# A change to a kernel

A Trainium2 kernel in raw Bass. Each change is traced through the code before it is run; then its result is given, and at the end why.

## The inputs

From the reference program:

~~~python
kernel_name = 'mk_adj_preln_d2_adj_r2_c76716'
_drawn_inputs = setup_inputs
def setup_inputs(seed: int=0):
    np.random.seed(seed)
    _w = jnp.asarray
    def _rec_inputs():
        import jax
        import jax.numpy as jnp
        _gk = jax.random.key(seed)
        x = -0.000929 + 1 * jax.random.normal(jax.random.fold_in(_gk, 1), (4096, 128), jnp.float32)
        _a = jax.random.bernoulli(jax.random.fold_in(_gk, 2), 0.00195312, (4096, 4096))
        _a = jnp.logical_or(_a, jnp.swapaxes(_a, -1, -2))
        _a = jnp.logical_or(_a, jnp.eye(4096, dtype=bool))
        adj = _a.astype(jnp.int32)
        return (x, adj)
    x, adj = _rec_inputs()
    def _L0_gnn_setup():
        import jax, jax.numpy as jnp
        import numpy as np
        from jax import lax
        N = 4096
        D = 128
        CHUNK = 128
        key = jax.random.key(seed)
        k1, k2 = jax.random.split(key)
        x = jax.random.normal(k1, (N, D), dtype=jnp.float32)
        adj = jax.random.randint(k2, (N, N), 0, 2, dtype=jnp.int32)
        return {'x': x, 'adj': adj}
    _L0_gnn_all = _L0_gnn_setup()
    _L0_gnn_in = {k: v for k, v in _L0_gnn_all.items() if k in ()}
    del _L0_gnn_all
    def _L1_gnn_setup():
        import jax, jax.numpy as jnp
        import numpy as np
        N = 4096
        D_IN = 128
        D_OUT = 128
        ALPHA = 0.2
        NEG = -9000000000000000.0
        key = jax.random.key(seed)
        k1, k2, k3, k4 = jax.random.split(key, 4)
        input = jax.random.normal(k1, (N, D_IN), dtype=jnp.float32)
        adj = jax.random.randint(k2, (N, N), 0, 2, dtype=jnp.int32)
        lim_w = 1.414 * np.sqrt(6.0 / (D_IN + D_OUT))
        W = jax.random.uniform(k3, (D_IN, D_OUT), jnp.float32, -lim_w, lim_w)
        lim_a = 1.414 * np.sqrt(6.0 / (2 * D_OUT + 1))
        a = jax.random.uniform(k4, (2 * D_OUT, 1), jnp.float32, -lim_a, lim_a)
        return {'input': input, 'adj': adj, 'W': W, 'a': a}
    _L1_gnn_all = _L1_gnn_setup()
    _L1_gnn_in = {k: v for k, v in _L1_gnn_all.items() if k in ('W', 'a')}
    del _L1_gnn_all
    return {'x': x, 'adj': adj, 'L1_gnn_W': _L1_gnn_in['W'], 'L1_gnn_a': _L1_gnn_in['a']}
def setup_inputs(seed=0):
    import zlib
    import numpy as np
    out = dict(_drawn_inputs(seed))
    spreads = {}
    factors = {}
    for name, (base, spread) in spreads.items():
        noise = np.random.default_rng([zlib.crc32(name.encode()), seed]).standard_normal(out[name].shape)
        drawn = base * np.exp(spread * noise) if base else spread * noise
        out[name] = jnp.asarray(drawn.astype(out[name].dtype))
    for name, factor in factors.items():
        out[name] = (out[name] * factor).astype(out[name].dtype)
    return out
~~~

## The kernel

This version passes the check below. Parts that the changes do not touch are left out, as marked.

~~~python
import concourse.bass as bass
from concourse import mybir
from contextlib import ExitStack
F32, F16, BF16, I32 = mybir.dt.float32, mybir.dt.float16, mybir.dt.bfloat16, mybir.dt.int32
ALU, ACT, AX = mybir.AluOpType, mybir.ActivationFunctionType, mybir.AxisListType
P = 128
N = 4096
D = 128
C = N // P
TI = 512
TILES = N // TI
ROWS = TI // P
PAIR = 2
STEPS = C // PAIR
UNIT = 4
UNITS = STEPS // UNIT
UCOLS = UNIT * PAIR * P
W = PAIR * TI
MARK = 1024.0
HSCALE = 4096.0
QUAD = 4
SUBSETS = 1 << QUAD
GROUPS = C // QUAD
WORDS = GROUPS * P
SLOTS = 8
MID = 64.5
EPS = 1e-5
FAR = 2.0 ** 93
ALPHA = 0.2
def gnn_two_layers(nc, x, adj, w, a, out):
    ctx = ExitStack()
    with ctx:
        def sb(name, shape, dt, at=None):
            return (at or ctx).enter_context(nc.sbuf_tensor(name, shape, dt))
        ident_b = sb("ident_b", [P, P], BF16)
        ident32 = sb("ident32", [P, P], F32)
        order_w = sb("order_w", [P, P], F16)
        best = sb("best", [P, N], F32)
        left = sb("left", [P, C, D], F32)
        x_rows = x.rearrange("(c p) d -> p c d", p=P)
        out_rows = out.rearrange("(c p) d -> p c d", p=P)
        absent_rows = nc.dram_tensor("absent_rows", (N, N), BF16).ap()
        subset_max = nc.dram_tensor("subset_max", (SUBSETS * WORDS, D), F32).ap()
        with ExitStack() as layer0:
            h_hi = sb("h_hi", [P, C, D], F16, layer0)
            h_lo = sb("h_lo", [P, C, D], F16, layer0)
            hs = sb("hs", [P, C, D], F32, layer0)
            bit_w = sb("bit_w", [P, QUAD, P], F16, layer0)
            word = sb("word", [P, ROWS, P], F32, layer0)
            prepare(nc, x_rows, hs, h_hi, h_lo, ident_b, ident32, order_w, bit_w, word)
            neighbour_max(nc, adj, absent_rows, subset_max, hs, h_hi, h_lo, ident_b, ident32, order_w, bit_w, word, best, left)
        with ExitStack() as layer1:
            x1 = sb("x1", [P, C, D], F32, layer1)
            wh = sb("wh", [P, C, D + 1], F32, layer1)
            score_t = sb("score_t", [P, N], F32, layer1)
            score_s = sb("score_s", [P, C], F32, layer1)
            project(nc, x_rows, w, a, ident32, best, left, x1, wh, score_t, score_s)
            attend(nc, absent_rows, out_rows, ident32, x1, wh, score_t, score_s)
def wait_apart(eng, sem, value, passed):
    eng.wait_ge(sem, value)
    eng.sem_inc(passed, 1)
def prepare(nc, x_rows, hs, h_hi, h_lo, ident_b, ident32, order_w, bit_w, word):
    ctx = ExitStack()
    with ctx:
        xs = ctx.enter_context(nc.sbuf_tensor("xs", [P, C, D], F32))
        diff_i = ctx.enter_context(nc.sbuf_tensor("diff_i", [P, P], I32))
        diff = ctx.enter_context(nc.sbuf_tensor("diff", [P, P], F32))
        word_i = ctx.enter_context(nc.sbuf_tensor("word_i", [P, ROWS, P], I32))
        stats = ctx.enter_context(nc.sbuf_tensor("ln1_stats", [P, C, 6], F32))
        mom = ctx.enter_context(nc.sbuf_tensor("ln1_mom", [P, C, 2], F32))
        std = ctx.enter_context(nc.sbuf_tensor("ln1_std", [P, C], F32))
        rstd = ctx.enter_context(nc.sbuf_tensor("ln1_rstd", [P, C], F32))
        eps = ctx.enter_context(nc.sbuf_tensor("ln1_eps", [P, 1], F32))
        sem = lambda name: ctx.enter_context(nc.semaphore(name))
        x_in = [sem(f"x_in{i}") for i in range(4)]
        iotas, consts, var_ready, std_ready, step = sem("iotas"), sem("consts"), sem("var_ready"), sem("std_ready"), sem("ln1_step")
        hs_ready, hi_ready = sem("hs_ready"), sem("hi_ready")
        G = C // 4
        with nc.Block() as block:
            @block.sync
            def _(sp):
                for i in range(4):
                    sp.dma_start(xs[:, i * G:(i + 1) * G, :], x_rows[:, i * G:(i + 1) * G, :]).then_inc(x_in[i], 16)
            @block.gpsimd
            def _(pool):
                pool.iota(diff_i[:, :], pattern=[[1, P]], base=0, channel_multiplier=-1).then_inc(iotas, 1)
                pool.iota(word_i[:, :, :], pattern=[[0, ROWS], [GROUPS, P]], base=0, channel_multiplier=0).then_inc(iotas, 1)
            @block.scalar
            def _(act):
                act.wait_ge(var_ready, 1)
                nc.scalar.activation(std[:, :], mom[:, :, 1], ACT.Sqrt, bias=eps[:, :]).then_inc(std_ready, 1)
                act.wait_ge(hs_ready, 1)
                nc.scalar.activation(h_hi[:, :, :], hs[:, :, :], ACT.Copy).then_inc(hi_ready, 1)
# ... lines 94 to 96 left out
                def link(ins):
                    n[0] += 1
                    ins.then_inc(step, 1)
                    dve.wait_ge(step, n[0])
# ... lines 101 to 134 left out
def neighbour_max(nc, adj, absent_rows, subset_max, hs, h_hi, h_lo, ident_b, ident32, order_w, bit_w, word, best, left):
    ctx = ExitStack()
    with ctx:
        sb = lambda name, shape, dt: ctx.enter_context(nc.sbuf_tensor(name, shape, dt))
        ps = lambda name, shape, dt: ctx.enter_context(nc.psum_tensor(name, shape, dt))
        sem = lambda name: ctx.enter_context(nc.semaphore(name))
        ALL = TILES * STEPS
        LOADS = TILES * UNITS
        NG = 3
        LAG = 10
        RESTS = 6
# ... lines 146 to 155 left out
        entry = sb("entry", [P, C, SLOTS], I32)
        found = sb("found", [P, NG, SLOTS, D], F32)
# ... lines 158 to 160 left out
        ones = sb("ones0", [P, P], F32)
# ... lines 162 to 170 left out
        mask_ready, flipped, edge_ready, ordered = sem("mask_ready"), sem("flipped"), sem("edge_ready"), sem("ordered")
# ... lines 172 to 174 left out
        topped, entry_ready, halved, reduced = sem("topped"), sem("entry_ready"), sem("halved"), sem("reduced")
        gathered = [sem(f"gathered{i}") for i in range(NG)]
        joined, cleared = sem("subset_joined"), sem("subset_cleared")
        saved = [sem(f"saved{i}") for i in range(4)]
        saved_one = sem("saved_one")
# ... lines 180 to 183 left out
        CHAINS = ((3, 1, 2), (7, 3, 4), (15, 7, 8), (11, 3, 8), (5, 1, 4), (13, 5, 8), (6, 2, 4), (14, 6, 8), (9, 1, 8), (10, 2, 8), (12, 4, 8))
        SINGLES = {1: 0, 2: 1, 4: 2, 8: 3}
# ... lines 186 to 190 left out
        with nc.Block() as block:
            @block.sync
            def _(sp):
# ... lines 194 to 208 left out
                for i in range(2):
                    sp.wait_ge(kept[i], 16 * (LOADS // 2))
                sp.wait_ge(flag_ready, 1)
                redo = sp.value_load(flag[0:1, 0:1], min_val=0, max_val=1)
                with sp.If(redo > 0):
# ... lines 214 to 220 left out
            def _(pool):
# ... lines 222 to 231 left out
                for i in range(4):
                    pool.wait_ge(saved[i], 48)
                for n in range(C):
                    pool.wait_ge(entry_ready, n + 1)
                    if n >= NG:
                        pool.wait_ge(reduced, n - NG + 1)
# ... lines 238 to 355 left out
            def _(dve):
                V = nc.vector
                def join(i):
                    m, part, bit = CHAINS[i]
                    if i >= 4:
                        dve.wait_ge(saved[i % 4], 16 * (i // 4))
                    if i:
                        dve.wait_ge(joined, i)
                    V.tensor_tensor(spare(i % 4), many_of(part), one_of(SINGLES[bit]), ALU.max).then_inc(joined, 1)
# ... lines 365 to 444 left out
                dve.wait_ge(topped, C + 1)
                V.tensor_scalar(over[:, 1:2], over[:, 0:1], float(WORDS), None, ALU.is_ge).then_inc(over_ready, 1)
                for n in range((ALL - 1 - STEPS - 2 - LAG) // QUAD + 1, C):
                    for i in range(3):
# ... lines 449 to 475 left out
def project(nc, x_rows, w, a, ident32, best, left, x1, wh, score_t, score_s):
    ctx = ExitStack()
    with ctx:
        sb = lambda name, shape, dt: ctx.enter_context(nc.sbuf_tensor(name, shape, dt))
        ps = lambda name, shape, dt: ctx.enter_context(nc.psum_tensor(name, shape, dt))
        sem = lambda name: ctx.enter_context(nc.semaphore(name))
        h = sb("h1", [P, C, D], F32)
        h_t = sb("h1_t", [P, N], F32)
        w_sb = sb("w_sb", [P, D], F32)
        w_t = sb("w_t", [P, D], F32)
        a12 = sb("a12", [P, 2], F32)
        a_wide = sb("a_wide", [P, D + 1], F32)
        wa = sb("wa", [P, D + 1], F32)
        ones = sb("ones", [P, D], F32)
        stats, mom = sb("ln2_stats", [P, C, 6], F32), sb("ln2_mom", [P, C, 2], F32)
        std, rstd, eps = sb("ln2_std", [P, C], F32), sb("ln2_rstd", [P, C], F32), sb("ln2_eps", [P, 1], F32)
        RINGB = 7
        banks = [ps(f"bank{i}", [P, 512], F32) for i in range(RINGB)]
        small_ps = ps("small_ps", [P, 512], F32)
        wt_ps, wa_ps, s_ps = small_ps[:, 0:D], small_ps[:, D:2 * D + 1], small_ps[:, 3 * D:3 * D + C]
        HALVES = 2
        GR = C // 4
        GH, CH = GR // HALVES, C // HALVES
        x_in, w_in = [sem(f"x1_in{i}") for i in range(HALVES)], sem("w_in")
        put = sem("put")
        took = sem("took")
        small_put, small_took = sem("small_put"), sem("small_took")
        joined = sem("joined_max")
        x1_made, eps_made, wide_made, mom_made, std_made, h_made, step = (sem(n) for n in (
            "x1_made", "eps_made", "wide_made", "mom_made", "std_made", "h_made", "ln2_step"))
        group = lambda t, g: t[:, g * 512:(g + 1) * 512]
        with nc.Block() as block:
            @block.sync
            def _(sp):
                sp.dma_start(w_sb[:, :], w).then_inc(w_in, 16)
                sp.dma_start(a12[:, 0:1], a[0:D, :]).then_inc(w_in, 16)
                sp.dma_start(a12[:, 1:2], a[D:2 * D, :]).then_inc(w_in, 16)
                for i in range(HALVES):
                    sp.dma_start(x1[:, i * CH:(i + 1) * CH, :], x_rows[:, i * CH:(i + 1) * CH, :]).then_inc(x_in[i], 16)
            @block.tensor
            def _(pe):
                def bank(i):
                    before = i - RINGB
                    if 0 <= before < GR:
                        pe.wait_ge(joined, before + 1)
                    elif before >= GR:
                        pe.wait_ge(took, before - GR + 1)
                    return banks[i % RINGB]
                for g in range(GR):
                    to = bank(g)
                    for c in range(4):
                        last = nc.tensor.transpose(to[:, c * P:(c + 1) * P], best[:, (g * 4 + c) * P:(g * 4 + c + 1) * P], ident32[:, :])
                    last.then_inc(put, 1)
                    if g == 3:
                        pe.wait_ge(w_in, 48)
                        nc.tensor.transpose(wt_ps, w_sb[:, :], ident32[:, :]).then_inc(small_put, 1)
                        pe.wait_ge(small_took, 1)
                        pe.wait_ge(wide_made, 1)
                        nc.tensor.matmul(wa_ps, w_t[:, :], a_wide[:, :], start=True, stop=True).then_inc(small_put, 1)
                for g in range(GR):
                    to = bank(GR + g)
                    pe.wait_ge(h_made, g + 1)
                    for c in range(4):
                        last = nc.tensor.transpose(to[:, c * P:(c + 1) * P], h[:, g * 4 + c, :], ident32[:, :])
                    last.then_inc(put, 1)
                pe.wait_ge(small_took, 2)
                for g in range(GR):
# ... lines 543 to 545 left out
                for c in range(C):
                    last = nc.tensor.matmul(s_ps[:, c:c + 1], h_t[:, c * P:(c + 1) * P], wa[:, D:D + 1], start=True, stop=True)
                last.then_inc(small_put, 1)
                for g in range(GR):
                    to = bank(3 * GR + g)
                    for c in range(4):
                        last = nc.tensor.matmul(to[:, c * P:(c + 1) * P], h_t[:, (g * 4 + c) * P:(g * 4 + c + 1) * P], w_sb[:, :],
                                                start=True, stop=True)
                    last.then_inc(put, 1)
            @block.scalar
            def _(act):
                act.wait_ge(small_put, 1)
                nc.scalar.activation(w_t[:, :], wt_ps, ACT.Copy).then_inc(small_took, 1)
                act.wait_ge(small_put, 2)
                nc.scalar.activation(wa[:, :], wa_ps, ACT.Copy).then_inc(small_took, 1)
                act.wait_ge(eps_made, 1)
                for i in range(HALVES):
                    act.wait_ge(mom_made, i + 1)
                    nc.scalar.activation(std[:, i * CH:(i + 1) * CH], mom[:, i * CH:(i + 1) * CH, 1], ACT.Sqrt, bias=eps[:, :]).then_inc(std_made, 1)
                for i in range(3 * GR):
                    g = i % GR
                    if i == 2 * GR:
                        act.wait_ge(small_put, 3)
                        nc.scalar.activation(score_s[:, :], s_ps, ACT.Copy)
                    act.wait_ge(put, GR + i + 1)
                    src = banks[(GR + i) % RINGB][:, :]
                    if i >= 2 * GR:
                        dst, src = wh[:, g * 4:(g + 1) * 4, 0:D], src.rearrange("p (c d) -> p c d", d=D)
                    else:
                        dst = group((h_t, score_t)[i // GR], g)
                    nc.scalar.activation(dst, src, ACT.Copy).then_inc(took, 1)
            @block.vector
            def _(dve):
                n = [0]
                def link(ins):
                    n[0] += 1
                    ins.then_inc(step, 1)
                    dve.wait_ge(step, n[0])
                def moments(i):
                    dve.wait_ge(x_in[i], 16)
                    for g in range(i * GH, (i + 1) * GH):
                        dve.wait_ge(put, g + 1)
                        lg = left[:, g * 4:(g + 1) * 4, :].rearrange("p c d -> p (c d)")
                        nc.vector.tensor_tensor(lg, banks[g % RINGB][:, :], lg, ALU.max).then_inc(joined, 1)
                    for g in range(i * GH, (i + 1) * GH):
                        dve.wait_ge(joined, g + 1)
                        xg = x1[:, g * 4:(g + 1) * 4, :].rearrange("p c d -> p (c d)")
                        lg = left[:, g * 4:(g + 1) * 4, :].rearrange("p c d -> p (c d)")
                        nc.vector.scalar_tensor_tensor(out=xg, in0=lg, scalar=1.0 / HSCALE, in1=xg,
                                                       op0=ALU.mult, op1=ALU.add).then_inc(x1_made, 1)
                    dve.wait_ge(x1_made, (i + 1) * GH)
                    for c in range(i * CH, (i + 1) * CH):
                        last = nc.vector.bn_stats(stats[:, c, :], x1[:, c, :])
                    link(last)
                    for c in range(i * CH, (i + 1) * CH):
                        last = nc.vector.bn_aggr(mom[:, c, :], stats[:, c, :])
                    last.then_inc(mom_made, 1)
                def normalise(i):
                    s_, r_ = std[:, i * CH:(i + 1) * CH], rstd[:, i * CH:(i + 1) * CH]
                    dve.wait_ge(std_made, i + 1)
                    link(nc.vector.reciprocal(r_, s_))
                    link(nc.vector.tensor_tensor(s_, r_, r_, ALU.mult))
                    link(nc.vector.scalar_tensor_tensor(out=s_, in0=mom[:, i * CH:(i + 1) * CH, 1], scalar=eps[:, :], in1=s_,
                                                        op0=ALU.add, op1=ALU.mult))
                    link(nc.vector.tensor_scalar(s_, s_, -0.5, 1.5, ALU.mult, ALU.add))
                    link(nc.vector.tensor_tensor(r_, r_, s_, ALU.mult))
                    for g in range(i * GH, (i + 1) * GH):
                        for c in range(g * 4, g * 4 + 4):
                            last = nc.vector.tensor_scalar(h[:, c, :], x1[:, c, :], mom[:, c, 0:1], rstd[:, c:c + 1], ALU.subtract, ALU.mult)
                        link(last)
                        hg = h[:, g * 4:(g + 1) * 4, :]
                        nc.vector.tensor_scalar(hg, hg, 0.0, None, ALU.max).then_inc(h_made, 1)
                nc.vector.memset(eps[:, :], EPS).then_inc(eps_made, 1)
                nc.vector.memset(wh[:, :, D:D + 1], 1.0)
                link(nc.vector.memset(ones[:, :], 1.0))
                dve.wait_ge(w_in, 48)
                nc.vector.tensor_copy(a_wide[:, D:D + 1], a12[:, 0:1])
                nc.vector.tensor_scalar(a_wide[:, 0:D], ones[:, :], a12[:, 1:2], None, ALU.mult).then_inc(wide_made, 1)
                for i in range(HALVES):
                    moments(i)
                    normalise(i)
def attend(nc, absent_rows, out_rows, ident32, x1, wh, score_t, score_s):
    ctx = ExitStack()
    with ctx:
        sb = lambda name, shape, dt: ctx.enter_context(nc.sbuf_tensor(name, shape, dt))
        ps = lambda name, shape, dt: ctx.enter_context(nc.psum_tensor(name, shape, dt))
        sem = lambda name: ctx.enter_context(nc.semaphore(name))
        RING = 4
        GONE = 3
        HALF = N // 2
        GW = 1024
        GB = GW // P
        GROUPS = N // GW
        TURNS = 3
        BATCH = 4
        BATCHES = C // BATCH
        y = sb("y", [P, RING, N], F32)
# ... lines 643 to 647 left out
        shift = sb("shift", [P, RING], F32)
        rden = sb("rden", [P, 2], F32)
        att = sb("att", [P, 2, BATCH, D], F32)
        low = sb("low", [P, 2, BATCH, D], F32)
        turn_ps = [ps(f"turn_ps{i}", [P, GW], F32) for i in range(TURNS)]
# ... lines 653 to 656 left out
        rden_made, normed = sem("rden_made"), sem("normed")
        low_made, low_exp, kept_made, joined, finished = sem("low_made"), sem("low_exp"), sem("kept_made"), sem("joined"), sem("finished")
        stored = [sem(f"stored{i}") for i in range(2)]
        half = lambda t, r, i: t[:, r, i * HALF:(i + 1) * HALF]
        with nc.Block() as block:
            @block.sync
            def _(sp):
                for r in range(C):
                    if r >= GONE:
                        sp.wait_ge(scored, r - GONE + 1)
                    sp.dma_start(gone[:, r % GONE, :], absent_rows[r * P:(r + 1) * P, :]).then_inc(gone_in[r % GONE], 16)
            @block.vector
            def _(dve):
                def lean(r):
                    if r >= RING:
                        dve.wait_ge(turned_g, (r - RING + 1) * GROUPS)
                    nc.vector.scalar_tensor_tensor(out=y[:, r % RING, :], in0=slope_t[:, :], scalar=slope_s[:, r:r + 1],
                                                   in1=score_t[:, :], op0=ALU.max, op1=ALU.add).then_inc(leaned, 1)
# ... lines 675 to 697 left out
                for i in range(2):
                    nc.vector.tensor_scalar(slope_t[:, i * HALF:(i + 1) * HALF], score_t[:, i * HALF:(i + 1) * HALF], ALPHA - 1.0, None,
                                            ALU.mult).then_inc(slopes, 1)
                dve.wait_ge(slopes, 3)
                for r in range(3):
                    lean(r)
                for r in range(2):
                    score(r)
                    pivot(r)
                for r in range(C):
# ... lines 708 to 715 left out
            @block.scalar
            def _(act):
                def weigh(r, i):
                    if i == 0:
                        act.wait_ge(shifted, r + 1)
                    nc.scalar.activation(half(y, r % RING, i), half(y, r % RING, i), ACT.Exp, bias=shift[:, r % RING:r % RING + 1]).then_inc(weighed, 1)
                def move(n):
                    act.wait_ge(turned_g, n + 1)
                    if n >= TURNS:
                        act.wait_ge(mixed, n - TURNS + 1)
                    nc.scalar.activation(turned[:, n % TURNS, :], turn_ps[n % TURNS][:, :], ACT.Copy).then_inc(moved, 1)
                def exp_low(o):
                    act.wait_ge(low_made, o + 1)
                    nc.scalar.activation(low[:, o % 2, :, :], low[:, o % 2, :, :], ACT.Exp).then_inc(low_exp, 1)
                for i in range(2):
                    weigh(0, i)
                for r in range(C):
                    for g in range(GROUPS):
                        if g % 2 == 0 and r + 1 < C:
                            weigh(r + 1, g // 2)
                        move(r * GROUPS + g)
                    if r >= 5 and (r - 5) % BATCH == 0:
                        exp_low((r - 5) // BATCH)
                exp_low(BATCHES - 1)
            @block.tensor
            def _(pe):
# ... lines 742 to 759 left out
                for n in range(2):
# ... lines 761 to 766 left out
            def _(pool):
                def cut(o):
# ... lines 769 to 778 left out
                    pool.wait_ge(finished, o + 1)
                    nc.gpsimd.dma_start(out_rows[:, o * BATCH:(o + 1) * BATCH, :], low[:, o % 2, :, :]).then_inc(stored[o % 2], 16)
                for o in range(BATCHES):
                    cut(o)
                for i in range(2):
                    pool.wait_ge(stored[i], 16 * (BATCHES // 2))
def kernel(x, adj, L1_gnn_W, L1_gnn_a):
# ... lines 786 to 790 left out
    for name, arr in (("x", x), ("adj", adj), ("w", L1_gnn_W), ("a", L1_gnn_a)):
        arr = np.ascontiguousarray(arr)
        arrays[name] = arr
        args.append(nc.dram_tensor(name, arr.shape, mybir.dt.from_np(arr.dtype), kind="ExternalInput").ap())
    out = nc.dram_tensor("out", (N, D), F32, kind="ExternalOutput").ap()
# ... lines 796 to 799 left out
~~~

## The check

Each version is built for the chip and then run in the instruction-level simulator with its race detector on. The run must end, and the outputs must be finite and agree with the reference within bounds. A version can fail by a data race, a semaphore race, a deadlock, NaN or inf, wrong values, a read of memory that it has not written, or a refusal by the build. The simulator fills memory that was never written with NaN and refuses most reads of bytes that still belong to an earlier tile.

## Change 1, to the kernel above

~~~diff
--- before.py
+++ after.py
@@ -23,6 +23,8 @@
 GROUPS = C // QUAD
 WORDS = GROUPS * P
 SLOTS = 8
+NG = 3
+LATE = 3
 MID = 64.5
 EPS = 1e-5
 FAR = 2.0 ** 93
@@ -35,31 +37,37 @@
         ident_b = sb("ident_b", [P, P], BF16)
         ident32 = sb("ident32", [P, P], F32)
         order_w = sb("order_w", [P, P], F16)
-        best = sb("best", [P, N], F32)
-        left = sb("left", [P, C, D], F32)
         x_rows = x.rearrange("(c p) d -> p c d", p=P)
         out_rows = out.rearrange("(c p) d -> p c d", p=P)
         absent_rows = nc.dram_tensor("absent_rows", (N, N), BF16).ap()
         subset_max = nc.dram_tensor("subset_max", (SUBSETS * WORDS, D), F32).ap()
-        with ExitStack() as layer0:
-            h_hi = sb("h_hi", [P, C, D], F16, layer0)
-            h_lo = sb("h_lo", [P, C, D], F16, layer0)
-            hs = sb("hs", [P, C, D], F32, layer0)
-            bit_w = sb("bit_w", [P, QUAD, P], F16, layer0)
-            word = sb("word", [P, ROWS, P], F32, layer0)
-            prepare(nc, x_rows, hs, h_hi, h_lo, ident_b, ident32, order_w, bit_w, word)
-            neighbour_max(nc, adj, absent_rows, subset_max, hs, h_hi, h_lo, ident_b, ident32, order_w, bit_w, word, best, left)
+        w_in, x1_in = ctx.enter_context(nc.semaphore("w_in")), ctx.enter_context(nc.semaphore("x1_in"))
+        w_sb = sb("w_sb", [P, D], F32)
+        a12 = sb("a12", [P, 2], F32)
+        x1 = sb("x1", [P, C, D], F32)
+        score_s = sb("score_s", [P, C], F32)
+        with ExitStack() as maxima:
+            best = sb("best", [P, N], F32, maxima)
+            left = sb("left", [P, C, D], F32, maxima)
+            entry = sb("entry", [P, C, SLOTS], I32, maxima)
+            found = sb("found", [P, NG, SLOTS, D], F32, maxima)
+            with ExitStack() as layer0:
+                h_hi = sb("h_hi", [P, C, D], F16, layer0)
+                h_lo = sb("h_lo", [P, C, D], F16, layer0)
+                bit_w = sb("bit_w", [P, QUAD, P], F16, layer0)
+                word = sb("word", [P, ROWS, P], F32, layer0)
+                prepare(nc, x_rows, w, a, w_sb, a12, w_in, x1, h_hi, h_lo, ident_b, ident32, order_w, bit_w, word)
+                neighbour_max(nc, adj, x_rows, absent_rows, subset_max, x1, x1_in, h_hi, h_lo, ident_b, ident32, order_w, bit_w, word,
+                              best, left, entry, found)
+            h_t = ctx.enter_context(nc.sbuf_tensor("h1_t", [P, N], F32, side="right"))
+            score_t = ctx.enter_context(nc.sbuf_tensor("score_t", [P, N], F32, side="right"))
+            project(nc, subset_max, w_sb, a12, w_in, ident32, best, left, entry, found, x1, x1_in, h_t, score_t, score_s)
         with ExitStack() as layer1:
-            x1 = sb("x1", [P, C, D], F32, layer1)
-            wh = sb("wh", [P, C, D + 1], F32, layer1)
-            score_t = sb("score_t", [P, N], F32, layer1)
-            score_s = sb("score_s", [P, C], F32, layer1)
-            project(nc, x_rows, w, a, ident32, best, left, x1, wh, score_t, score_s)
-            attend(nc, absent_rows, out_rows, ident32, x1, wh, score_t, score_s)
+            attend(nc, absent_rows, out_rows, ident32, w_sb, h_t, x1, score_t, score_s)
 def wait_apart(eng, sem, value, passed):
     eng.wait_ge(sem, value)
     eng.sem_inc(passed, 1)
-def prepare(nc, x_rows, hs, h_hi, h_lo, ident_b, ident32, order_w, bit_w, word):
+def prepare(nc, x_rows, w, a, w_sb, a12, w_in, hs, h_hi, h_lo, ident_b, ident32, order_w, bit_w, word):
     ctx = ExitStack()
     with ctx:
         xs = ctx.enter_context(nc.sbuf_tensor("xs", [P, C, D], F32))
@@ -81,6 +89,9 @@
             def _(sp):
                 for i in range(4):
                     sp.dma_start(xs[:, i * G:(i + 1) * G, :], x_rows[:, i * G:(i + 1) * G, :]).then_inc(x_in[i], 16)
+                sp.dma_start(w_sb[:, :], w).then_inc(w_in, 16)
+                sp.dma_start(a12[:, 0:1], a[0:D, :]).then_inc(w_in, 16)
+                sp.dma_start(a12[:, 1:2], a[D:2 * D, :]).then_inc(w_in, 16)
             @block.gpsimd
             def _(pool):
                 pool.iota(diff_i[:, :], pattern=[[1, P]], base=0, channel_multiplier=-1).then_inc(iotas, 1)
@@ -132,7 +143,8 @@
                 nc.vector.sem_inc(hs_ready, 1)
                 dve.wait_ge(hi_ready, 1)
                 nc.vector.tensor_tensor(h_lo[:, :, :], hs[:, :, :], h_hi[:, :, :], ALU.subtract)
-def neighbour_max(nc, adj, absent_rows, subset_max, hs, h_hi, h_lo, ident_b, ident32, order_w, bit_w, word, best, left):
+def neighbour_max(nc, adj, x_rows, absent_rows, subset_max, hs, x1_in, h_hi, h_lo, ident_b, ident32, order_w, bit_w, word,
+                  best, left, entry, found):
     ctx = ExitStack()
     with ctx:
         sb = lambda name, shape, dt: ctx.enter_context(nc.sbuf_tensor(name, shape, dt))
@@ -140,7 +152,6 @@
         sem = lambda name: ctx.enter_context(nc.semaphore(name))
         ALL = TILES * STEPS
         LOADS = TILES * UNITS
-        NG = 3
         LAG = 10
         RESTS = 6
         stage = sb("stage", [P, 2, ROWS, UCOLS], I32)
@@ -153,8 +164,6 @@
         acc = sb("acc", [P, 2, 2, W], F32)
         keys = sb("keys", [P, 2, ROWS, WORDS], F32)
         tops = sb("tops", [P, C, SLOTS], F32)
-        entry = sb("entry", [P, C, SLOTS], I32)
-        found = sb("found", [P, NG, SLOTS, D], F32)
         neg = sb("neg", [P, 1], F32)
         far = sb("far", [P, 1], F32)
         mid = sb("mid", [P, 1], F32)
@@ -206,6 +215,10 @@
                     if n + 2 < LOADS:
                         load(n + 2)
                     keep(n)
+                    if n == UNITS * 2:
+                        sp.wait_ge(joined, len(CHAINS))
+                        sp.wait_ge(saved_one, 64)
+                        sp.dma_start(hs[:, :, :], x_rows).then_inc(x1_in, 16)
                 for i in range(2):
                     sp.wait_ge(kept[i], 16 * (LOADS // 2))
                 sp.wait_ge(flag_ready, 1)
@@ -231,7 +244,7 @@
                 pool.wait_ge(saved_one, 64)
                 for i in range(4):
                     pool.wait_ge(saved[i], 48)
-                for n in range(C):
+                for n in range(C - LATE):
                     pool.wait_ge(entry_ready, n + 1)
                     if n >= NG:
                         pool.wait_ge(reduced, n - NG + 1)
@@ -444,7 +457,7 @@
                 V.tensor_reduce(over[:, 0:1], tops[:, :, SLOTS - 1], AX.X, ALU.max).then_inc(topped, 1)
                 dve.wait_ge(topped, C + 1)
                 V.tensor_scalar(over[:, 1:2], over[:, 0:1], float(WORDS), None, ALU.is_ge).then_inc(over_ready, 1)
-                for n in range((ALL - 1 - STEPS - 2 - LAG) // QUAD + 1, C):
+                for n in range((ALL - 1 - STEPS - 2 - LAG) // QUAD + 1, C - LATE):
                     for i in range(3):
                         halve(n, i)
                 dve.wait_ge(summed, 1)
@@ -473,45 +486,41 @@
                         V.tensor_tensor(best[:, bass.ds(q * TI, TI)], best[:, bass.ds(q * TI, TI)], acc[:, 0, 0, 0:TI], ALU.max).then_inc(again_max, 1)
                         wait_apart(dve, again_max, (q + 1) * (C * (P // 2) + 3), passed_dve)
                 dve.end_ifs()
-def project(nc, x_rows, w, a, ident32, best, left, x1, wh, score_t, score_s):
+def project(nc, subset_max, w_sb, a12, w_in, ident32, best, left, entry, found, x1, x1_in, h_t, score_t, score_s):
     ctx = ExitStack()
     with ctx:
         sb = lambda name, shape, dt: ctx.enter_context(nc.sbuf_tensor(name, shape, dt))
         ps = lambda name, shape, dt: ctx.enter_context(nc.psum_tensor(name, shape, dt))
         sem = lambda name: ctx.enter_context(nc.semaphore(name))
         h = sb("h1", [P, C, D], F32)
-        h_t = sb("h1_t", [P, N], F32)
-        w_sb = sb("w_sb", [P, D], F32)
         w_t = sb("w_t", [P, D], F32)
-        a12 = sb("a12", [P, 2], F32)
         a_wide = sb("a_wide", [P, D + 1], F32)
         wa = sb("wa", [P, D + 1], F32)
         ones = sb("ones", [P, D], F32)
         stats, mom = sb("ln2_stats", [P, C, 6], F32), sb("ln2_mom", [P, C, 2], F32)
-        std, rstd, eps = sb("ln2_std", [P, C], F32), sb("ln2_rstd", [P, C], F32), sb("ln2_eps", [P, 1], F32)
+        var, rstd, shift = sb("ln2_var", [P, C], F32), sb("ln2_rstd", [P, C], F32), sb("ln2_shift", [P, C], F32)
+        square, std, eps = sb("ln2_square", [P, C], F32), sb("ln2_std", [P, C], F32), sb("ln2_eps", [P, 1], F32)
         RINGB = 7
         banks = [ps(f"bank{i}", [P, 512], F32) for i in range(RINGB)]
         small_ps = ps("small_ps", [P, 512], F32)
         wt_ps, wa_ps, s_ps = small_ps[:, 0:D], small_ps[:, D:2 * D + 1], small_ps[:, 3 * D:3 * D + C]
-        HALVES = 2
         GR = C // 4
-        GH, CH = GR // HALVES, C // HALVES
-        x_in, w_in = [sem(f"x1_in{i}") for i in range(HALVES)], sem("w_in")
-        put = sem("put")
-        took = sem("took")
+        PARTS = ((0, 4), (4, 7), (7, 8))
+        put, took = sem("put"), sem("took")
         small_put, small_took = sem("small_put"), sem("small_took")
-        joined = sem("joined_max")
-        x1_made, eps_made, wide_made, mom_made, std_made, h_made, step = (sem(n) for n in (
-            "x1_made", "eps_made", "wide_made", "mom_made", "std_made", "h_made", "ln2_step"))
+        joined, x1_made, wide_made, h_made = sem("joined"), sem("x1_made"), sem("wide_made"), sem("h_made")
+        gathered = sem("late_gathered")
+        halved, reduced = sem("late_halved"), sem("late_reduced")
+        mom_made, std_made = sem("mom_made"), sem("std_made")
+        scaled, step = sem("ln2_scaled"), sem("ln2_step")
         group = lambda t, g: t[:, g * 512:(g + 1) * 512]
         with nc.Block() as block:
-            @block.sync
-            def _(sp):
-                sp.dma_start(w_sb[:, :], w).then_inc(w_in, 16)
-                sp.dma_start(a12[:, 0:1], a[0:D, :]).then_inc(w_in, 16)
-                sp.dma_start(a12[:, 1:2], a[D:2 * D, :]).then_inc(w_in, 16)
-                for i in range(HALVES):
-                    sp.dma_start(x1[:, i * CH:(i + 1) * CH, :], x_rows[:, i * CH:(i + 1) * CH, :]).then_inc(x_in[i], 16)
+            @block.gpsimd
+            def _(pool):
+                for n in range(C - LATE, C):
+                    for s in range(SLOTS):
+                        nc.gpsimd.indirect_dma_start(found[:, n % NG, s, :], None, subset_max,
+                                                     bass.IndirectOffsetOnAxis(entry[:, n, s:s + 1], 0)).then_inc(gathered, 16)
             @block.tensor
             def _(pe):
                 def bank(i):
@@ -521,23 +530,28 @@
                     elif before >= GR:
                         pe.wait_ge(took, before - GR + 1)
                     return banks[i % RINGB]
-                for g in range(GR):
+                def rows(g):
                     to = bank(g)
                     for c in range(4):
                         last = nc.tensor.transpose(to[:, c * P:(c + 1) * P], best[:, (g * 4 + c) * P:(g * 4 + c + 1) * P], ident32[:, :])
                     last.then_inc(put, 1)
-                    if g == 3:
-                        pe.wait_ge(w_in, 48)
-                        nc.tensor.transpose(wt_ps, w_sb[:, :], ident32[:, :]).then_inc(small_put, 1)
-                        pe.wait_ge(small_took, 1)
-                        pe.wait_ge(wide_made, 1)
-                        nc.tensor.matmul(wa_ps, w_t[:, :], a_wide[:, :], start=True, stop=True).then_inc(small_put, 1)
-                for g in range(GR):
+                def columns(g):
                     to = bank(GR + g)
-                    pe.wait_ge(h_made, g + 1)
+                    pe.wait_ge(h_made, (g + 1) * 4)
                     for c in range(4):
                         last = nc.tensor.transpose(to[:, c * P:(c + 1) * P], h[:, g * 4 + c, :], ident32[:, :])
                     last.then_inc(put, 1)
+                for g in range(4):
+                    rows(g)
+                pe.wait_ge(w_in, 48)
+                nc.tensor.transpose(wt_ps, w_sb[:, :], ident32[:, :]).then_inc(small_put, 1)
+                pe.wait_ge(small_took, 1)
+                pe.wait_ge(wide_made, 1)
+                nc.tensor.matmul(wa_ps, w_t[:, :], a_wide[:, :], start=True, stop=True).then_inc(small_put, 1)
+                for g in range(4, GR):
+                    rows(g)
+                for g in range(GR):
+                    columns(g)
                 pe.wait_ge(small_took, 2)
                 for g in range(GR):
                     to = bank(2 * GR + g)
@@ -546,85 +560,97 @@
                 for c in range(C):
                     last = nc.tensor.matmul(s_ps[:, c:c + 1], h_t[:, c * P:(c + 1) * P], wa[:, D:D + 1], start=True, stop=True)
                 last.then_inc(small_put, 1)
-                for g in range(GR):
-                    to = bank(3 * GR + g)
-                    for c in range(4):
-                        last = nc.tensor.matmul(to[:, c * P:(c + 1) * P], h_t[:, (g * 4 + c) * P:(g * 4 + c + 1) * P], w_sb[:, :],
-                                                start=True, stop=True)
-                    last.then_inc(put, 1)
             @block.scalar
             def _(act):
+                def move(i):
+                    g = i % GR
+                    act.wait_ge(put, GR + i + 1)
+                    nc.scalar.activation(group((h_t, score_t)[i // GR], g), banks[(GR + i) % RINGB][:, :], ACT.Copy).then_inc(took, 1)
                 act.wait_ge(small_put, 1)
                 nc.scalar.activation(w_t[:, :], wt_ps, ACT.Copy).then_inc(small_took, 1)
                 act.wait_ge(small_put, 2)
                 nc.scalar.activation(wa[:, :], wa_ps, ACT.Copy).then_inc(small_took, 1)
-                act.wait_ge(eps_made, 1)
-                for i in range(HALVES):
+                for i, (lo, hi) in enumerate(PARTS):
                     act.wait_ge(mom_made, i + 1)
-                    nc.scalar.activation(std[:, i * CH:(i + 1) * CH], mom[:, i * CH:(i + 1) * CH, 1], ACT.Sqrt, bias=eps[:, :]).then_inc(std_made, 1)
-                for i in range(3 * GR):
-                    g = i % GR
-                    if i == 2 * GR:
-                        act.wait_ge(small_put, 3)
-                        nc.scalar.activation(score_s[:, :], s_ps, ACT.Copy)
-                    act.wait_ge(put, GR + i + 1)
-                    src = banks[(GR + i) % RINGB][:, :]
-                    if i >= 2 * GR:
-                        dst, src = wh[:, g * 4:(g + 1) * 4, 0:D], src.rearrange("p (c d) -> p c d", d=D)
-                    else:
-                        dst = group((h_t, score_t)[i // GR], g)
-                    nc.scalar.activation(dst, src, ACT.Copy).then_inc(took, 1)
+                    nc.scalar.activation(std[:, lo * 4:hi * 4], mom[:, lo * 4:hi * 4, 1], ACT.Sqrt, bias=eps[:, :]).then_inc(std_made, 1)
+                    act.wait_ge(scaled, i + 1)
+                    for g in range(lo, hi):
+                        for c in range(g * 4, g * 4 + 4):
+                            nc.scalar.activation(h[:, c, :], x1[:, c, :], ACT.Relu, scale=rstd[:, c:c + 1], bias=shift[:, c:c + 1]).then_inc(h_made, 1)
+                        if g > lo:
+                            move(g - 1)
+                    move(hi - 1)
+                for g in range(GR):
+                    move(GR + g)
+                act.wait_ge(small_put, 3)
+                nc.scalar.activation(score_s[:, :], s_ps, ACT.Copy)
             @block.vector
             def _(dve):
+                V = nc.vector
                 n = [0]
                 def link(ins):
                     n[0] += 1
                     ins.then_inc(step, 1)
                     dve.wait_ge(step, n[0])
-                def moments(i):
-                    dve.wait_ge(x_in[i], 16)
-                    for g in range(i * GH, (i + 1) * GH):
-                        dve.wait_ge(put, g + 1)
-                        lg = left[:, g * 4:(g + 1) * 4, :].rearrange("p c d -> p (c d)")
-                        nc.vector.tensor_tensor(lg, banks[g % RINGB][:, :], lg, ALU.max).then_inc(joined, 1)
-                    for g in range(i * GH, (i + 1) * GH):
-                        dve.wait_ge(joined, g + 1)
-                        xg = x1[:, g * 4:(g + 1) * 4, :].rearrange("p c d -> p (c d)")
-                        lg = left[:, g * 4:(g + 1) * 4, :].rearrange("p c d -> p (c d)")
-                        nc.vector.scalar_tensor_tensor(out=xg, in0=lg, scalar=1.0 / HSCALE, in1=xg,
-                                                       op0=ALU.mult, op1=ALU.add).then_inc(x1_made, 1)
-                    dve.wait_ge(x1_made, (i + 1) * GH)
-                    for c in range(i * CH, (i + 1) * CH):
-                        last = nc.vector.bn_stats(stats[:, c, :], x1[:, c, :])
+                def halve(b, i):
+                    have, at = SLOTS >> i + 1, b - (C - LATE)
+                    if i == 0:
+                        if at == 0:
+                            dve.wait_ge(gathered, 16 * SLOTS * LATE)
+                    else:
+                        dve.wait_ge(halved, 2 * at + i)
+                    low, high = found[:, b % NG, 0:have, :], found[:, b % NG, have:2 * have, :]
+                    if have > 1:
+                        V.tensor_tensor(low, low, high, ALU.max).then_inc(halved, 1)
+                    else:
+                        V.tensor_tensor(left[:, b:b + 1, :], low, high, ALU.max).then_inc(reduced, 1)
+                def join(g):
+                    dve.wait_ge(put, g + 1)
+                    lg = left[:, g * 4:(g + 1) * 4, :].rearrange("p c d -> p (c d)")
+                    V.tensor_tensor(lg, banks[g % RINGB][:, :], lg, ALU.max).then_inc(joined, 1)
+                def add(g):
+                    dve.wait_ge(joined, g + 1)
+                    xg = x1[:, g * 4:(g + 1) * 4, :].rearrange("p c d -> p (c d)")
+                    lg = left[:, g * 4:(g + 1) * 4, :].rearrange("p c d -> p (c d)")
+                    V.scalar_tensor_tensor(out=xg, in0=lg, scalar=1.0 / HSCALE, in1=xg, op0=ALU.mult, op1=ALU.add).then_inc(x1_made, 1)
+                def moments(lo, hi):
+                    for g in range(lo, hi):
+                        join(g)
+                    for g in range(lo, hi):
+                        add(g)
+                    for g in range(lo, hi):
+                        dve.wait_ge(x1_made, g + 1)
+                        for c in range(g * 4, g * 4 + 4):
+                            last = V.bn_stats(stats[:, c, :], x1[:, c, :])
                     link(last)
-                    for c in range(i * CH, (i + 1) * CH):
-                        last = nc.vector.bn_aggr(mom[:, c, :], stats[:, c, :])
-                    last.then_inc(mom_made, 1)
-                def normalise(i):
-                    s_, r_ = std[:, i * CH:(i + 1) * CH], rstd[:, i * CH:(i + 1) * CH]
-                    dve.wait_ge(std_made, i + 1)
-                    link(nc.vector.reciprocal(r_, s_))
-                    link(nc.vector.tensor_tensor(s_, r_, r_, ALU.mult))
-                    link(nc.vector.scalar_tensor_tensor(out=s_, in0=mom[:, i * CH:(i + 1) * CH, 1], scalar=eps[:, :], in1=s_,
-                                                        op0=ALU.add, op1=ALU.mult))
-                    link(nc.vector.tensor_scalar(s_, s_, -0.5, 1.5, ALU.mult, ALU.add))
-                    link(nc.vector.tensor_tensor(r_, r_, s_, ALU.mult))
-                    for g in range(i * GH, (i + 1) * GH):
-                        for c in range(g * 4, g * 4 + 4):
-                            last = nc.vector.tensor_scalar(h[:, c, :], x1[:, c, :], mom[:, c, 0:1], rstd[:, c:c + 1], ALU.subtract, ALU.mult)
-                        link(last)
-                        hg = h[:, g * 4:(g + 1) * 4, :]
-                        nc.vector.tensor_scalar(hg, hg, 0.0, None, ALU.max).then_inc(h_made, 1)
-                nc.vector.memset(eps[:, :], EPS).then_inc(eps_made, 1)
-                nc.vector.memset(wh[:, :, D:D + 1], 1.0)
-                link(nc.vector.memset(ones[:, :], 1.0))
+                    for c in range(lo * 4, hi * 4):
+                        last = V.bn_aggr(mom[:, c, :], stats[:, c, :])
+                    link(last)
+                    V.sem_inc(mom_made, 1)
+                    cut = lambda t: t[:, lo * 4:hi * 4]
+                    mean, spread = mom[:, lo * 4:hi * 4, 0], mom[:, lo * 4:hi * 4, 1]
+                    V.tensor_scalar(cut(var), spread, EPS, None, ALU.add)
+                    dve.wait_ge(std_made, PARTS.index((lo, hi)) + 1)
+                    link(V.reciprocal(cut(rstd), cut(std)))
+                    link(V.tensor_tensor(cut(square), cut(rstd), cut(rstd), ALU.mult))
+                    link(V.tensor_tensor(cut(square), cut(square), cut(var), ALU.mult))
+                    link(V.tensor_scalar(cut(square), cut(square), -0.5, 1.5, ALU.mult, ALU.add))
+                    link(V.tensor_tensor(cut(rstd), cut(rstd), cut(square), ALU.mult))
+                    V.scalar_tensor_tensor(out=cut(shift), in0=mean, scalar=-1.0, in1=cut(rstd), op0=ALU.mult, op1=ALU.mult).then_inc(scaled, 1)
+                V.memset(eps[:, :], EPS)
+                link(V.memset(ones[:, :], 1.0))
                 dve.wait_ge(w_in, 48)
-                nc.vector.tensor_copy(a_wide[:, D:D + 1], a12[:, 0:1])
-                nc.vector.tensor_scalar(a_wide[:, 0:D], ones[:, :], a12[:, 1:2], None, ALU.mult).then_inc(wide_made, 1)
-                for i in range(HALVES):
-                    moments(i)
-                    normalise(i)
-def attend(nc, absent_rows, out_rows, ident32, x1, wh, score_t, score_s):
+                V.tensor_copy(a_wide[:, D:D + 1], a12[:, 0:1])
+                V.tensor_scalar(a_wide[:, 0:D], ones[:, :], a12[:, 1:2], None, ALU.mult).then_inc(wide_made, 1)
+                dve.wait_ge(x1_in, 16)
+                for lo, hi in PARTS:
+                    if hi == GR:
+                        for b in range(C - LATE, C):
+                            for i in range(3):
+                                halve(b, i)
+                        dve.wait_ge(reduced, LATE)
+                    moments(lo, hi)
+def attend(nc, absent_rows, out_rows, ident32, w_sb, h_t, x1, score_t, score_s):
     ctx = ExitStack()
     with ctx:
         sb = lambda name, shape, dt: ctx.enter_context(nc.sbuf_tensor(name, shape, dt))
@@ -639,6 +665,7 @@
         TURNS = 3
         BATCH = 4
         BATCHES = C // BATCH
+        wh = sb("wh", [P, C, D + 1], F32)
         y = sb("y", [P, RING, N], F32)
         gone = sb("gone", [P, GONE, N], BF16)
         turned = sb("turned", [P, TURNS, GW], F32)
@@ -657,6 +684,8 @@
         rden_made, normed = sem("rden_made"), sem("normed")
         low_made, low_exp, kept_made, joined, finished = sem("low_made"), sem("low_exp"), sem("kept_made"), sem("joined"), sem("finished")
         stored = [sem(f"stored{i}") for i in range(2)]
+        last_done = sem("last_done")
+        wh_put, wh_made, wh_ones = sem("wh_put"), sem("wh_made"), sem("wh_ones")
         half = lambda t, r, i: t[:, r, i * HALF:(i + 1) * HALF]
         with nc.Block() as block:
             @block.sync
@@ -665,6 +694,11 @@
                     if r >= GONE:
                         sp.wait_ge(scored, r - GONE + 1)
                     sp.dma_start(gone[:, r % GONE, :], absent_rows[r * P:(r + 1) * P, :]).then_inc(gone_in[r % GONE], 16)
+                o = BATCHES - 1
+                sp.wait_ge(last_done, 1)
+                sp.dma_start(out_rows[:, o * BATCH:(o + 1) * BATCH, :], low[:, o % 2, :, :]).then_inc(stored[o % 2], 16)
+                for i in range(2):
+                    sp.wait_ge(stored[i], 16 * (BATCHES // 2))
             @block.vector
             def _(dve):
                 def lean(r):
@@ -699,11 +733,12 @@
                     nc.vector.tensor_scalar(slope_t[:, i * HALF:(i + 1) * HALF], score_t[:, i * HALF:(i + 1) * HALF], ALPHA - 1.0, None,
                                             ALU.mult).then_inc(slopes, 1)
                 dve.wait_ge(slopes, 3)
-                for r in range(3):
+                for r in range(2):
                     lean(r)
-                for r in range(2):
                     score(r)
                     pivot(r)
+                nc.vector.memset(wh[:, :, D:D + 1], 1.0).then_inc(wh_ones, 1)
+                lean(2)
                 for r in range(C):
                     if r + 2 < C:
                         score(r + 2)
@@ -713,6 +748,18 @@
                     if r + 3 < C:
                         lean(r + 3)
                 norm(C - 1)
+                o = BATCHES - 1
+                al, ll = att[:, o % 2, :, :], low[:, o % 2, :, :]
+                dve.wait_ge(finished, BATCHES - 2)
+                dve.wait_ge(stored[o % 2], 16 * (o // 2))
+                dve.wait_ge(normed, C)
+                nc.vector.tensor_scalar(ll, al, 0.0, None, ALU.min).then_inc(low_made, 1)
+                nc.vector.tensor_scalar(al, al, 0.0, -1.0, ALU.max, ALU.add).then_inc(kept_made, 1)
+                dve.wait_ge(kept_made, BATCHES)
+                nc.vector.tensor_tensor(al, al, x1[:, o * BATCH:(o + 1) * BATCH, :], ALU.add).then_inc(joined, 1)
+                dve.wait_ge(joined, BATCHES)
+                dve.wait_ge(low_exp, BATCHES)
+                nc.vector.tensor_tensor(ll, ll, al, ALU.add).then_inc(last_done, 1)
             @block.scalar
             def _(act):
                 def weigh(r, i):
@@ -727,6 +774,9 @@
                 def exp_low(o):
                     act.wait_ge(low_made, o + 1)
                     nc.scalar.activation(low[:, o % 2, :, :], low[:, o % 2, :, :], ACT.Exp).then_inc(low_exp, 1)
+                for i in range(GROUPS):
+                    act.wait_ge(wh_put, i + 1)
+                    nc.scalar.activation(wh[:, i * GB:(i + 1) * GB, 0:D], turn_ps[i % TURNS][:, :].rearrange("p (c d) -> p c d", d=D), ACT.Copy).then_inc(wh_made, 1)
                 for i in range(2):
                     weigh(0, i)
                 for r in range(C):
@@ -757,6 +807,15 @@
                         last = nc.tensor.matmul(out_ps[r % 2][:, :], turned[:, n % TURNS, c * P:(c + 1) * P], wh[:, g * GB + c, :],
                                                 start=g == 0 and c == 0, stop=g == GROUPS - 1 and c == GB - 1)
                     last.then_inc(mixed, 1)
+                for i in range(GROUPS):
+                    if i >= TURNS:
+                        pe.wait_ge(wh_made, i - TURNS + 1)
+                    for c in range(GB):
+                        last = nc.tensor.matmul(turn_ps[i % TURNS][:, c * P:(c + 1) * P], h_t[:, (i * GB + c) * P:(i * GB + c + 1) * P], w_sb[:, :],
+                                                start=True, stop=True)
+                    last.then_inc(wh_put, 1)
+                pe.wait_ge(wh_made, GROUPS)
+                pe.wait_ge(wh_ones, 1)
                 for n in range(2):
                     turn(n)
                 for n in range(C * GROUPS):
@@ -778,10 +837,8 @@
                     nc.gpsimd.tensor_tensor(low[:, o % 2, :, :], low[:, o % 2, :, :], att[:, o % 2, :, :], ALU.add).then_inc(finished, 1)
                     pool.wait_ge(finished, o + 1)
                     nc.gpsimd.dma_start(out_rows[:, o * BATCH:(o + 1) * BATCH, :], low[:, o % 2, :, :]).then_inc(stored[o % 2], 16)
-                for o in range(BATCHES):
+                for o in range(BATCHES - 1):
                     cut(o)
-                for i in range(2):
-                    pool.wait_ge(stored[i], 16 * (BATCHES // 2))
 def kernel(x, adj, L1_gnn_W, L1_gnn_a):
     import numpy as np
     import concourse.bacc as bacc
~~~

### Trace

1. The diff, in order.
- Constants: `NG` and `LATE = 3` become module level.
- Top function: `w_sb`, `a12`, `x1`, `score_s`, `w_in` and `x1_in` move outward. `best`, `left`, `entry` and `found` go under `maxima`. `h_t` and `score_t` are allocated with `side="right"`. `hs` becomes `x1`.
- `prepare`: three weight DMAs on `w_in`.
- `neighbour_max`: SP reloads `hs` from `x_rows` at `n == UNITS * 2`. The gather and the tail halving stop at `C - LATE`.
- `project`: late gathers on Pool, `PARTS`, normalising on ACT, and the wh matmuls removed.
- `attend`: `wh` is made through `turn_ps`. Batch 7 moves from Pool to DVE, with the SP store and final waits. The `lean` order changes. `low_made`, `kept_made` and `joined` get a second producer.

2. Space. In `neighbour_max` the growth is `w_sb` 512, `a12` 8 and `score_s` 128 bytes; `entry` and `found` only change owner. In `attend`, `best` and `left` (32768 bytes) are gone, while `h_t` (16384) and the small weights arrive, so it shrinks. `project` holds about 120 KiB. The `neighbour_max` total includes left-out lines and cannot be formed.

3. Weights and the x reload. `w_in` receives 3 × 16 = 48, and both readers wait 48. The reload overwrites `hs` after `sp.wait_ge(joined, len(CHAINS))`, which is 11 joins, and `saved_one` 64, which is four stores. Those are the printed users of `hs`; `h_hi` and `h_lo` were finished in `prepare`. The rest of the body is partly left out, including where the joins sit. `dve.wait_ge(x1_in, 16)` precedes the first `add`. No fault shows.

4. Late gathers. n = 29, 30, 31 use slots 2, 0, 1, last used by n = 26, 27, 28, whose halving ended in the earlier block. There are 24 DMAs × 16 = 384, and DVE waits `16 * SLOTS * LATE` = 384, the full total, so partial increments cannot mislead it.
`halve`: at = 0 waits halved 1, then 2; at = 1 waits 3, then 4; at = 2 waits 5, then 6. Each is the sum of first and second steps so far. `reduced` 3 precedes `moments(7, 8)`, which reads `left` 28..31. Closed.

5. Could `project` deadlock over the banks? rows(7) takes bank 0 and waits joined 1, from part 0. columns(3) waits joined 5, which is join(4) in part 1; DVE gets there after part 0, needing only `std_made` 1. columns(6) waits joined 8, which is join(7) in part 2. DVE reaches it after part 1 with `std_made` 2, which ACT issued before move(6) waits put 15. columns(7) waits took 1. bank(16) waits took 2 and bank(23) waits took 9, so h_t is complete before the `s_ps` matmuls. put ends at 8 + 8 + 8 = 24, the last value `move(15)` waits for, granted that the left-out loop adds one per group. No cycle.

6. Operands in `project`. ACT reads `rstd` and `shift` after `scaled`. The writes of `rstd` are linked, and `shift` carries the increment. `eps` is memset ahead of the linked `ones` memset on the same engine, well before `mom_made`. `h_made` at four per group matches `(g + 1) * 4`. The Relu form, relu(rstd·x − mean·rstd), equals the old subtract, multiply and max.

7. wh in `attend`. Groups 0..3 use `turn_ps` 0, 1, 2, 0; group 3 waits wh_made 1. ACT copies 8 × 128 columns into `wh[..., 0:D]`. PE waits wh_made 4 and wh_ones 1 before `turn(0)`, so `turn_ps` is free and `wh` is whole. ACT makes these copies before `weigh(0)`, and PE's wh matmuls need nothing from weigh. Each 128-column output stays in one bank.

8. Batch 7, data. DVE uses slot 1 of `att` and `low`. `dve.wait_ge(finished, BATCHES - 2)` is 6, so cuts 0..5 are finished; cut(5) was the last user of slot 1. `stored[1]` 48 covers o = 1, 3, 5. SP then stores, and both sems reach 64. Data is safe, but cut(6) on Pool is not covered by `finished` 6.

9. Batch 7, semaphores. DVE adds one to each of `low_made`, `kept_made` and `joined`, then waits `kept_made` 8 and `joined` 8. Seven earlier increments must therefore come from cuts 0..6. `cut` is partly left out; its `finished` add on Pool and these totals place the producers there.
Can DVE's `low_made` stand in for cut(6)'s? ACT issues `exp_low(6)` at r = 29, waiting 7, before the moves of r = 30 and 31. DVE waits `normed` 32, and norm(31) needs those moves through the matmuls. So cut(6)'s low_made is in before DVE adds its own. Ordered.

10. The same question for `kept_made`. In cut(6) the low op must read `att` before the kept op overwrites it, so kept comes after low_made 7. ACT waits only for low_made, so the path through `normed` 32 says nothing of cut(6)'s kept op. `finished` 6 and `stored[1]` 48 stop at cut(5). Hence DVE's
`nc.vector.tensor_scalar(al, al, 0.0, -1.0, ALU.max, ALU.add).then_inc(kept_made, 1)`
is unordered with Pool's seventh kept increment.
With six in from cuts 0..5, the value 7 that Pool needs before its cut(6) add can come from DVE rather than Pool. Pool would then read `att[0]` before its own kept result is complete. The Trainium skill's GPSIMD page says consecutive Pool instructions are no barrier and that completion gates only what waits on the semaphore.

11. `joined` has the same shape. DVE increments it after `kept_made` 8, which proves cut(6)'s kept op but not its add. Pool's value 7 of `joined` can also be met by DVE's increment. `finished` has Pool alone, and `low_exp` has ACT alone, so neither is doubtful.
Timing makes the bad order unlikely: eight moves and two rows of matmuls stand between. Nothing in the semaphores forces it, and the race detector judges order.

12. Weighing. `project` and the wh path hold. The fault met first is the pair of counters `kept_made` and `joined`, shared by Pool's cut(6) and DVE's batch 7, where a wait for 7 can be met by either engine. The Pool waits themselves are in left-out lines, which leaves some doubt. The forecast is a semaphore race in `attend`.

Verdict before the run: it fails with a semaphore race (chance of passing: 30 in 100).

### Result

The version failed with a semaphore race.

~~~text
SemaphoreRace: DVE (I-9803) increments semaphore 187:kept_made from 7 to 8 and is not ordered after Pool (I-12879)'s wait for it >= 7, which can be met by Pool (I-12877) (incremented it to 7) and also by this update: on hardware the wait may pass after either.
~~~

## Trying a fix

Steps 10 and 11 found it: I-9803 is DVE's batch 7 `kept_made` increment, 7 to 8; I-12879 is likely cut(6)'s wait for 7, I-12877 its own increment. `joined` repeats it. Private counters for DVE cure both and, unlike waiting `finished` 7, keep the overlap with Pool.

~~~diff
--- before.py
+++ after.py
@@ -686,4 +686,5 @@
         stored = [sem(f"stored{i}") for i in range(2)]
         last_done = sem("last_done")
+        last_kept, last_joined = sem("last_kept"), sem("last_joined")
         wh_put, wh_made, wh_ones = sem("wh_put"), sem("wh_made"), sem("wh_ones")
         half = lambda t, r, i: t[:, r, i * HALF:(i + 1) * HALF]
@@ -755,8 +756,8 @@
                 dve.wait_ge(normed, C)
                 nc.vector.tensor_scalar(ll, al, 0.0, None, ALU.min).then_inc(low_made, 1)
-                nc.vector.tensor_scalar(al, al, 0.0, -1.0, ALU.max, ALU.add).then_inc(kept_made, 1)
-                dve.wait_ge(kept_made, BATCHES)
-                nc.vector.tensor_tensor(al, al, x1[:, o * BATCH:(o + 1) * BATCH, :], ALU.add).then_inc(joined, 1)
-                dve.wait_ge(joined, BATCHES)
+                nc.vector.tensor_scalar(al, al, 0.0, -1.0, ALU.max, ALU.add).then_inc(last_kept, 1)
+                dve.wait_ge(last_kept, 1)
+                nc.vector.tensor_tensor(al, al, x1[:, o * BATCH:(o + 1) * BATCH, :], ALU.add).then_inc(last_joined, 1)
+                dve.wait_ge(last_joined, 1)
                 dve.wait_ge(low_exp, BATCHES)
                 nc.vector.tensor_tensor(ll, ll, al, ALU.add).then_inc(last_done, 1)
~~~

Pool's seventh waits on `kept_made` and `joined` can now be met by Pool alone, and DVE waits for its own 1. `low_made` stays shared, but its eighth increment follows `exp_low(6)` through `normed` 32, hence the seven counted. Two more semaphores should fit. The remaining risk is a hidden fault in the last store or a left-out wait; passing is likely. Chance of passing: 86 in 100.

The patched version stopped with an error in the simulator.

~~~text
RuntimeError: Attempt to update semaphore #191 stored1 but it's being used by a software dma
~~~

### A second try, on top of the first

The race on `kept_made` is not reported again and `joined` raised none before the stop; the run now shows a fault it hid. The message says that semaphore 191, `stored1`, takes an update while a software DMA uses it. Pool's `nc.gpsimd.dma_start` in cuts 1, 3 and 5 adds 16 each to `stored[1]`. Batch 7 has o = 7, so the added `sp.dma_start` of `low[:, o % 2, :, :]` ends in `.then_inc(stored[o % 2], 16)`: the same semaphore, from the SP queue. That added line set it off. SP's store needs its own semaphore. Then `stored[0]` ends at 64 from cuts 0, 2, 4 and 6, `stored[1]` at 48, and the new one at 16, so the final waits must follow. DVE's wait for 48 stays right. Moving the store back to Pool would undo the change.

~~~diff
--- before.py
+++ after.py
@@ -686,5 +686,5 @@
         stored = [sem(f"stored{i}") for i in range(2)]
         last_done = sem("last_done")
-        last_kept, last_joined = sem("last_kept"), sem("last_joined")
+        last_kept, last_joined, last_stored = sem("last_kept"), sem("last_joined"), sem("last_stored")
         wh_put, wh_made, wh_ones = sem("wh_put"), sem("wh_made"), sem("wh_ones")
         half = lambda t, r, i: t[:, r, i * HALF:(i + 1) * HALF]
@@ -698,7 +698,8 @@
                 o = BATCHES - 1
                 sp.wait_ge(last_done, 1)
-                sp.dma_start(out_rows[:, o * BATCH:(o + 1) * BATCH, :], low[:, o % 2, :, :]).then_inc(stored[o % 2], 16)
+                sp.dma_start(out_rows[:, o * BATCH:(o + 1) * BATCH, :], low[:, o % 2, :, :]).then_inc(last_stored, 16)
                 for i in range(2):
-                    sp.wait_ge(stored[i], 16 * (BATCHES // 2))
+                    sp.wait_ge(stored[i], 16 * (BATCHES // 2 - i))
+                sp.wait_ge(last_stored, 16)
             @block.vector
             def _(dve):
~~~

Only Pool's software DMAs now add to `stored`, and only SP's store adds to `last_stored`. The waits ask for 64, 48 and 16, the exact totals, so every output row has landed at the end without a deadlock. `w_in`, `x1_in` and `gathered` each have one issuing engine. One more semaphore is the only cost. What remains is the comparison of the values, which has not been reached yet; a pass is likely. Chance of passing: 90 in 100.

The patched version passed the check.

The check passed, so the two private counters and `last_stored` together close both faults; no run tested `last_joined` alone, and the patched version was not run on a chip. The patch cures both and adds no order between DVE and Pool, so batch 7 stays on DVE and SP and may still overlap cut(6). It costs three semaphores. The printed code shows no other place to mend: `low_made` stays shared, but ordered. Pool's own increments of `kept_made` and `joined` and its waits on them are in left-out lines; the message shows those on `kept_made`, while those on `joined` are inferred.

## Why change 1 failed

For a wait for at least a count, another increment is safe when it is ordered after the wait, or after the increments that the wait counted; it races when it is ordered after neither and the wait can also be met by it in place of a counted one. The message states the first half. In the earlier kernel only Pool ran `cut`, so program order likely protected the counters.

The second fault has its own rule, which comes from the simulator's error: a semaphore that software DMAs update cannot also take the completion of an SP DMA. Before the change Pool issued every output store, so each `stored` semaphore had one kind of DMA.

Whether a chip is harmed by the race is unclear. The Trainium skill's GPSIMD page says that consecutive Pool instructions are no barrier between cores, but Pool's operands are left out, and a path of moves and matmuls stands before DVE's batch 7.

The trace in hindsight. The forecast was right. Step 10 decided it: `finished` 6 and `stored[1]` 48 "stop at cut(5)", and the order through `normed` 32 does not cover Pool's kept op.

Step 8's "both sems reach 64" counted rightly but missed that `stored[1]` would be updated by Pool's software DMAs and by SP's DMA, which the simulator refuses. That fault was hidden behind the race.

Step 2's "`project` holds about 120 KiB" is high: seven tensors of 16 KiB or 12 KiB and 1 KiB `entry` make 109 KiB, and the small ones bring about 114 KiB. It decided nothing.

Steps 9 and 10 rested on left-out `cut` and `norm` lines for the Pool order and the wait; the message confirms the wait. Step 11's `joined` was never reported by itself; the patched version removes that sharing too. Step 9's finding that `low_made` was ordered fits the last run, which left it shared and passed.

To carry over. When one batch of a counted chain moves to another engine, check each semaphore it still increments: for each wait on it, by whatever engine, that does not count the moved increment, that increment has to be ordered after the wait or after the increments that the wait counts; otherwise add such an order or give the moved batch its own semaphore. A store that moves from Pool's queue to SP's needs another semaphore when software DMAs still update the old one.
